# A change to a kernel

A Trainium2 kernel in Tile for eight cores. Each change is traced through the code before it is run; then its result is given, and at the end why.

## The inputs

From the reference program:

~~~python
kernel_name = 'mk_adj_preln_d2_adj_r2_1d5219'
_drawn_inputs = setup_float32
def setup_float32(seed: int=0):
    np.random.seed(seed)
    _w = jnp.asarray
    def _rec_inputs():
        import jax
        import jax.numpy as jnp
        _gk = jax.random.key(0)
        x = -0.0002928 + 1 * jax.random.normal(jax.random.fold_in(_gk, 1), (2048, 256), jnp.float32)
        _a = jax.random.bernoulli(jax.random.fold_in(_gk, 2), 0.0078125, (2048, 2048))
        _a = jnp.logical_or(_a, jnp.swapaxes(_a, -1, -2))
        _a = jnp.logical_or(_a, jnp.eye(2048, dtype=bool))
        _af = _a.astype(jnp.float32)
        _af = _af * jax.random.uniform(jax.random.fold_in(_gk, 3), (2048, 2048), jnp.float32, 0.05, 1000000000.0)
        adj = _af
        return (x, adj)
    x, adj = _rec_inputs()
    def _L0_gnn_setup():
        import jax, jax.numpy as jnp
        import numpy as np
        N_HEADS = 4
        N_HIDDEN = 256
        SLOPE = 0.01
        NEG = -1000000000.0
        key = jax.random.key(0)
        k1, k2, k3, k4 = jax.random.split(key, 4)
        N, F_IN = (4096, 256)
        h = jax.random.normal(k1, (N, F_IN), dtype=jnp.float32)
        W = jax.random.normal(k2, (F_IN, N_HIDDEN * N_HEADS), dtype=jnp.float32) * 0.05
        a = jax.random.normal(k3, (N_HEADS, 2 * N_HIDDEN, 1), dtype=jnp.float32) * 0.05
        adj_mat = jnp.where(jax.random.uniform(k4, (N, N)) < 0.01, 0.0, NEG).astype(jnp.float32)
        return {'h': h, 'adj_mat': adj_mat, 'W': W, 'a': a}
    _L0_gnn_all = _L0_gnn_setup()
    _L0_gnn_in = {k: v for k, v in _L0_gnn_all.items() if k in ('W', 'a')}
    del _L0_gnn_all
    def _L1_gnn_setup():
        import jax, jax.numpy as jnp
        import numpy as np
        N = 4096
        F_IN = 256
        F_OUT = 256
        DENSITY = 0.01
        key = jax.random.key(0)
        k_x, k_adj, k_w, k_b = jax.random.split(key, 4)
        input_features = jax.random.normal(k_x, (N, F_IN), dtype=jnp.float32)
        adj = (jax.random.uniform(k_adj, (N, N)) < DENSITY).astype(jnp.float32)
        idx = jnp.arange(N)
        adj = adj.at[idx, idx].set(1.0)
        W = jax.random.normal(k_w, (F_IN, F_OUT), dtype=jnp.float32) / np.sqrt(F_IN)
        b = jax.random.normal(k_b, (F_OUT,), dtype=jnp.float32) * 0.01
        return {'input_features': input_features, 'adj': adj, 'W': W, 'b': b}
    _L1_gnn_all = _L1_gnn_setup()
    _L1_gnn_in = {k: v for k, v in _L1_gnn_all.items() if k in ('W', 'b')}
    del _L1_gnn_all
    return {'x': x, 'adj': adj, 'L0_gnn_W': _L0_gnn_in['W'], 'L0_gnn_a': _L0_gnn_in['a'], 'L1_gnn_W': _L1_gnn_in['W'], 'L1_gnn_b': _L1_gnn_in['b']}
def setup_float32(seed=0):
    import zlib
    import numpy as np
    out = dict(_drawn_inputs(seed))
    spreads = {}
    factors = {'L1_gnn_b': 6.897}
    for name, (base, spread) in spreads.items():
        noise = np.random.default_rng([zlib.crc32(name.encode()), seed]).standard_normal(out[name].shape)
        drawn = base * np.exp(spread * noise) if base else spread * noise
        out[name] = jnp.asarray(drawn.astype(out[name].dtype))
    for name, factor in factors.items():
        out[name] = (out[name] * factor).astype(out[name].dtype)
    return out
def setup_inputs():
    return {k: jnp.asarray(v).astype(jnp.bfloat16) for k, v in setup_float32(0).items()}
~~~

## The kernel

This version passes the check below. Lines that stand in the diff are not repeated here, as marked.

~~~python
import concourse.bass as bass
import concourse.tile as tile
from concourse import mybir
from concourse.libnrt import PhysicalAddress
from concourse.replica_groups import get_dma_mask_from_physical, logical_to_physical_core_id
BF = mybir.dt.bfloat16
F16 = mybir.dt.float16
F32 = mybir.dt.float32
I32 = mybir.dt.int32
ALU = mybir.AluOpType
ACT = mybir.ActivationFunctionType
AX = mybir.AxisListType
GROUPS = [list(range(8))]
N = 2048
F = 256
# ... lines 16 to 26 stand in the diff
def rank_route(arm, src_rank, dst_rank):
    base = arm.logical - arm.logical % 8
    node = arm.node_id_4
    src = PhysicalAddress.from_phys(logical_to_physical_core_id(base + src_rank, node))
    dst = PhysicalAddress.from_phys(logical_to_physical_core_id(base + dst_rank, node))
    return dst.pnc, dst.rid, get_dma_mask_from_physical(src.phys, dst.phys)
def kernel(tc, ins, outs):
    nc = tc.nc
    x, adj, W, a = ins["x"], ins["adj"], ins["L0_gnn_W"], ins["L0_gnn_a"]
    W1, b1 = ins["L1_gnn_W"], ins["L1_gnn_b"]
    out = outs[0]
# ... lines 38 to 45 stand in the diff
        nc.sync.dma_start(out=a16[:], in_=a[:, :, :].flatten().rearrange("(r p) -> r p", p=128))
        Wt = sb.tile([128, 2, H * F], BF, name="Wt")
        for ft in range(2):
            nc.sync.dma_start(out=Wt[:, ft, :], in_=W[ft * 128 : (ft + 1) * 128, :])
        adjall = sb.tile([128, 2, N], BF, name="adjall")
        adjt = [[adjall[:, t, c * 1024 : (c + 1) * 1024] for c in range(2)] for t in range(2)]
        adjr = adj[:, :].rearrange("(p t) j -> p t j", t=2)
        for t, lo, hi in ((0, 0, 1024), (0, 1024, 2048), (1, 0, 1024), (1, 1024, 1536), (1, 1536, 2048)):
            nc.sync.dma_start(out=adjall[:, t, lo:hi], in_=adjr[:, t, lo:hi])
        W1t = sb.tile([128, 2, F], BF, name="W1t")
# ... lines 56 to 61 stand in the diff
            return src[t][r // 4][:, s : s + 255 : 2]
        nc.scalar.preload_act_table_set("natural_log_exp_and_others")
        identt = sb.tile([128, 128], BF, name="identt")
        nc.gpsimd.memset(identt[:], 0.0)
        nc.gpsimd.affine_select(
            out=identt[:], in_=identt[:], compare_op=ALU.not_equal, fill=1.0,
            base=0, pattern=[[-1, 128]], channel_multiplier=1,
        )
        ident = identt[:]
        ones = sb.tile([128, 256], BF, name="ones")
        nc.vector.memset(ones[:], 1.0)
        hone = ones[:, 0:1]
        epst = sb.tile([128, 1], F32, name="epst")
        nc.vector.memset(epst[:], 1e-5)
        mine = sb.tile([128, 2, FO], BF, name="mine")
        nc.vector.memset(mine[:, :, F:FO], float(H))
        every2 = [sb.tile([128, 8, F], BF, name=f"res{t}") for t in range(2)]
# ... lines 79 to 85 stand in the diff
            st = wk.tile([128, 6], F32, tag="bnst", name="bnst")
            nc.vector.bn_stats(st[:], s)
            mv = sb.tile([128, 2], F32, name=nm + "mv")
            nc.vector.bn_aggr(mv[:], st[:])
            return mv
        def ln_b(mv, nm):
            lnv = wk.tile([128, 1], F32, tag="lnv", name="lnv")
            nc.scalar.activation(lnv[:], mv[:, 1:2], ACT.Ln, bias=epst[:])
            rstd = sb.tile([128, 1], F32, name=nm + "rstd")
            nc.scalar.activation(rstd[:], lnv[:], ACT.Exp, scale=-0.5)
            return rstd
        def ln_relu_dve(d, s, mv, rstd):
            z = wk.tile([128, F], BF, tag="lnz", name="lnz")
            nc.vector.tensor_scalar(z[:], s, mv[:, 0:1], rstd[:], op0=ALU.subtract, op1=ALU.mult)
            nc.vector.tensor_scalar(d, z[:], 0.0, None, op0=ALU.max)
        def ln_nmr(mv, rstd, nm):
            nmr = sb.tile([128, 1], F32, name=nm + "nmr")
            nc.vector.scalar_tensor_tensor(
                nmr[:], in0=mv[:, 0:1], scalar=-1.0, in1=rstd[:], op0=ALU.mult, op1=ALU.mult
            )
            return nmr
        def ln_relu_act(d, s, rstd, nmr):
# ... lines 108 to 114 stand in the diff
            m = amx[t, 0]
            nc.vector.tensor_tensor(m[:], m[:], adjt[t][1][:, lo : lo + 512], op=ALU.max)
        diag = sb.tile([128, 2, 128], BF, name="diag")
        def amax_comb(t):
            m = amx[t, 0]
            nc.vector.tensor_tensor(m[:], m[:], amx[t, 1][:], op=ALU.max)
        def amax_fold(t, w_):
            m = amx[t, 0]
            nc.vector.tensor_tensor(m[:, 0:w_], m[:, 0:w_], m[:, w_ : 2 * w_], op=ALU.max)
        am = sb.tile([128, 2], F32, name="am")
        def amax_max(t, w_):
            nc.vector.tensor_reduce(
                am[:, t : t + 1], amx[t, 0][:, 0:w_], axis=AX.X, op=ALU.max, negate=True
            )
        def amax_diag(t):
            nc.gpsimd.tensor_scalar(diag[:, t, :], ident, am[:, t : t + 1], 1.0, op0=ALU.mult, op1=ALU.mult)
        def true_max_attention(sl):
            ds = bass.ds
            one = lambda nm, shape, dt=BF: sb.tile(shape, dt, name="tm_" + nm)
            Vs = one("Vs", [128, H, 8])
            v32 = V32[:].rearrange("p t h s -> p h s t")
            vview = Vs[:].rearrange("p h (l s t) -> p h l s t", l=2, s=2)
            nc.vector.tensor_copy(vview[:, :, 0], v32)
# ... lines 138 to 144 stand in the diff
            vh = one("vh", [128, 8])
            si = one("si", [128, 1], F32)
            hq = one("hq", [128, 2, 128])
            z = one("z", [128, 16, 128], F32)
            mx = one("mx", [128, 1], F32)
            zs = one("zs", [128, 1], F32)
            E = one("E", [128, 16, 128])
            Er = one("Er", [128, 128])
            ET = one("ET", [128, 128])
            o = one("o", [128, F])
            oT = one("oT", [128, 2, 128])
# ... lines 156 to 163 stand in the diff
            def close(k):
                nc.tensor.matmul(sl[k], lhsT=zero[:], rhs=zero[:], start=False, stop=True)
            def turn(k, src):
                nc.tensor.matmul(sl[k], lhsT=src, rhs=ident, start=True, stop=True)
            with tc.For_i(0, NT, 1) as q:
                nc.vector.tensor_copy(hr[:], hall[:, ds(q, 1), 0:F].rearrange("p o f -> p (o f)"))
                for ft in range(2):
                    turn(ft, hr[:, ft * 128 : (ft + 1) * 128])
                    nc.vector.tensor_copy(hTa[:, ft, ds(q, 1), :].rearrange("f o p -> f (o p)"), sl[ft])
# ... lines 173 to 180 stand in the diff
                    nc.vector.tensor_copy(wc[:], Wt[:, :, ds(h * F, F)])
                    for k in range(4):
                        c = k // 2 * 4 + k % 2
                        nc.tensor.matmul(
                            sl[0][:, 0:1], lhsT=hTt[:, k % 2, :], rhs=vh[:, c : c + 1], start=k == 0, stop=k == 3
                        )
                    nc.vector.tensor_copy(si[:], sl[0][:, 0:1])
                    with tc.For_i(0, NT, 1) as q:
                        nc.vector.tensor_copy(hq[:], hTa[:, :, ds(q, 1), :].rearrange("f k o p -> f k (o p)"))
                        for k in range(4):
                            c = k // 2 * 4 + 2 + k % 2
                            nc.tensor.matmul(
                                sl[0], lhsT=vh[:, c : c + 1].to_broadcast([128, 128]), rhs=hq[:, k % 2],
                                start=k == 0, stop=k == 3,
                            )
                        nc.vector.tensor_scalar(
                            z[:, ds(q, 1), :].rearrange("i o p -> i (o p)"), sl[0], si[:], None, op0=ALU.add
                        )
                    nc.vector.scalar_tensor_tensor(zf, in0=zf, scalar=0.01, in1=zf, op0=ALU.mult, op1=ALU.max)
                    nc.vector.tensor_tensor(z[:], z[:], at[:], op=ALU.add)
                    nc.vector.tensor_reduce(mx[:], zf, axis=AX.X, op=ALU.max, negate=True)
                    nc.scalar.activation(E[:].rearrange("i q p -> i (q p)"), zf, ACT.Exp, bias=mx[:], accum_out=zs[:])
                    nc.vector.tensor_scalar(zs[:], zs[:], float(H), None, op0=ALU.mult)
                    nc.vector.reciprocal(zs[:], zs[:])
                    init(1)
                    init(2)
                    with tc.For_i(0, NT, 1) as q:
                        nc.vector.tensor_copy(Er[:], E[:, ds(q, 1), :].rearrange("i o p -> i (o p)"))
                        nc.vector.tensor_copy(hr[:], hall[:, ds(q, 1), 0:F].rearrange("p o f -> p (o f)"))
                        turn(0, Er[:])
                        nc.vector.tensor_copy(ET[:], sl[0])
                        for k in range(2):
                            nc.tensor.matmul(
                                sl[1 + k], lhsT=ET[:], rhs=hr[:, k * 128 : (k + 1) * 128], start=False, stop=False
                            )
                    for k in range(2):
                        close(1 + k)
                        nc.vector.tensor_scalar(o[:, k * 128 : (k + 1) * 128], sl[1 + k], zs[:], None, op0=ALU.mult)
                    for k in range(2):
                        turn(3 * k, o[:, k * 128 : (k + 1) * 128])
                        nc.vector.tensor_copy(oT[:, k], sl[3 * k])
                    for c in range(2):
                        cs = slice(c * 128, (c + 1) * 128)
                        for k in range(2):
                            nc.tensor.matmul(sl[1 + c], lhsT=oT[:, k], rhs=wc[:, k, cs], start=k == 0, stop=k == 1)
                        acc_ = xa[:, ds(t, 1), cs].rearrange("i o f -> i (o f)")
                        nc.vector.tensor_tensor(acc_, acc_, sl[1 + c], op=ALU.add)
            nc.vector.tensor_copy(xt[:], xa[:])
            nc.vector.memset(Wt[:], 0.0)
        sched = tc.manual_schedule(
            engines={
                mybir.EngineType.PE, mybir.EngineType.Activation, mybir.EngineType.DVE, mybir.EngineType.Pool
            }
        )
        sched.__enter__()
        warmup(14)
        mv0 = ln_a(xt[:, 0, :], "l00")
        rs0 = ln_b(mv0, "l00")
# ... lines 239 to 245 stand in the diff
        z0 = [wk.tile([128, F], BF, tag="lnz", name="lnz") for t in range(2)]
        for t, (mv, rs) in enumerate(((mv0, rs0), (mv1, rs1))):
            nc.vector.tensor_scalar(z0[t][:], xt[:, t, :], mv[:, 0:1], rs[:], op0=ALU.subtract, op1=ALU.mult)
        for t in range(2):
            nc.vector.tensor_scalar(mine[:, t, 0:F], z0[t][:], 0.0, None, op0=ALU.max)
# ... lines 251 to 258 stand in the diff
            eng_copy(WT[ft][:, half * 4 : half * 4 + 4, :], p[:])
        w_trans(0, 0, nc.scalar.copy)
        w_trans(0, 1, nc.vector.tensor_copy)
        w_trans(1, 0, nc.scalar.copy)
        for t in range(2):
            for dt in range(2):
                nc.tensor.transpose(
# ... lines 266 to 280 stand in the diff
            nc.tensor.matmul(
                p[:], lhsT=ones[:, 0:128], rhs=diag[:, t : t + 1, :].to_broadcast([128, 4, 128]),
# ... lines 283 to 289 stand in the diff
                    nc.tensor.matmul(
                        pv[:, ft, h * 2 : h * 2 + 2], lhsT=WT[ft][:, h * 2 + dt, :], rhs=aTv[:, h, dt, :],
                        start=dt == 0, stop=dt == 1,
                    )
        amax_half(0, 0)
        g_trans(0, 0)
        vmm(0, range(H))
        vmm(1, (0, 1))
        g_trans(0, 1)
        vmm(1, (2, 3))
        amax_half(0, 1)
        V = sb.tile([128, 2, H, 2], BF, name="V")
        nc.scalar.copy(V[:].rearrange("p t h s -> p t (h s)"), pv[:])
        amax_comb(0)
        ssq = sb.tile([128, 1], BF, name="ssq")
        vsq = wk.tile([128, 16], F32, tag="vsq", name="vsq")
        with nc.allow_low_precision(reason="compared with a bound that has slack"):
# ... lines 307 to 313 stand in the diff
            for ft in range(2):
                nc.tensor.matmul(
                    pd[:, t, :], lhsT=hT[:, ft, t * 128 : (t + 1) * 128], rhs=V[:, ft, :, 1],
                    start=ft == 0, stop=ft == 1,
                )
        pq = bank([128, 1])
        nc.tensor.matmul(pq[:], lhsT=ones[:, 0:128], rhs=ssq[:], start=True, stop=True)
        amax_half(1, 0)
# ... lines 322 to 348 stand in the diff
            pS.append(p)
            for h2 in range(2):
                for ft in range(2):
                    h = hp * 2 + h2
                    nc.tensor.matmul(
                        p[:, h2, :], lhsT=V[:, ft, h, 0:1].to_broadcast([128, 128]), rhs=hT[:, ft, :],
                        start=ft == 0, stop=ft == 1,
# ... lines 356 to 454 stand in the diff
        rz = sb.tile([128, 2, H], F32, name="rz")
        Y = [sb.tile([128, H, F], BF, name=f"Y{t}") for t in range(2)]
# ... lines 457 to 468 stand in the diff
            pY[t, hp] = p
            for h2 in range(2):
                for ft in range(2):
                    nc.tensor.transpose(p[:, h2, ft, :], Y[t][:, hp * 2 + h2, ft * 128 : (ft + 1) * 128], ident)
        def ycopy(t, hp, act):
            dst = YT[t][:, hp * 2 : hp * 2 + 2]
            if act:
                nc.scalar.copy(dst, pY[t, hp][:])
            else:
                nc.vector.tensor_copy(dst, pY[t, hp][:])
        def resid(t):
            px[t] = bank([128, F], nm="px")
            nc.tensor.matmul(px[t][:], lhsT=ident, rhs=xt[:, t, :], start=True, stop=False)
        def proj(t, hp):
            for h in (2 * hp, 2 * hp + 1):
                for ft in range(2):
                    nc.tensor.matmul(
                        px[t][:], lhsT=YT[t][:, h, ft, :], rhs=Wt[:, ft, h * F : (h + 1) * F],
                        start=False, stop=h == H - 1 and ft == 1,
                    )
        mvs = {}
        def layer_norm(t, between=lambda: None):
            st = wk.tile([128, 6], F32, tag="bnst", name="bnst")
            nc.vector.bn_stats(st[:], px[t][:])
            between()
            mv = sb.tile([128, 2], F32, name=f"l1{t}mv")
            nc.vector.bn_aggr(mv[:], st[:])
            zp = wk.tile([128, F], F32, tag="zp", name="zp")
            nc.vector.tensor_scalar(zp[:], px[t][:], mv[:, 0:1], 0.0, op0=ALU.subtract, op1=ALU.max)
            mvs[t] = mv, zp
        def layer_out(cc, t):
            mv, zp = mvs[t]
            rs = ln_b(mv, f"l1{t}")
            nc.vector.tensor_scalar(h1[t][:], zp[:], rs[:], None, op0=ALU.mult)
# ... lines 503 to 520 stand in the diff
            dst = AT[:, jp * 2 : jp * 2 + 2, :]
            if act:
# ... lines 523 to 575 stand in the diff
            for jp in range(2, 8):
                a_trans(jp, jp % 2 == 0)
            for t, inc in ((0, inc0), (1, inc1)):
                cc.wait_inc(cc.sems[t], inc, acquire=[every1[t][:]])
            cc.wait_inc(cc.sems[2], incc, acquire=[cntr[:]])
        for w_ in (512, 256, 128):
            nc.vector.tensor_tensor(acc[:, :, 0:w_], acc[:, :, 0:w_], acc[:, :, w_ : 2 * w_], op=ALU.add)
        nc.vector.tensor_reduce(rows[:], acc[:, :, 0:128], axis=AX.X, op=ALU.add)
        deg = sb.tile([128, 2], F32, name="deg")
        nc.vector.tensor_reduce(deg[:], cntr[:].rearrange("p r t -> p t r"), axis=AX.X, op=ALU.add)
        rdeg = sb.tile([128, 2], F32, name="rdeg")
        nc.vector.reciprocal(rdeg[:], deg[:])
        Z = [bank([128, 2, 128], nm="Z") for t in range(2)]
        def z_part(tj, t, fts=(0, 1)):
            for ft in fts:
                for r in range(8):
                    nc.tensor.matmul(
                        Z[t][:, ft, :], lhsT=every1[tj][:, r, ft * 128 : (ft + 1) * 128],
                        rhs=AT[:, 2 * r + tj, t * 128 : (t + 1) * 128],
                        start=tj == 0 and r == 0 and ft == 0, stop=tj == 1 and r == 7 and ft == 1,
                    )
        z_part(0, 0)
        z_part(0, 1, (0,))
        z_part(1, 0)
        z_part(0, 1, (1,))
        ratio = sb.tile([128, 2], F32, name="ratio")
        nc.vector.tensor_tensor(ratio[:], rows[:], rdeg[:], op=ALU.mult)
        def x1b(t):
            nc.vector.scalar_tensor_tensor(
                x1[:, t, :], in0=b1t[:], scalar=ratio[:, t : t + 1], in1=x1[:, t, :], op0=ALU.mult, op1=ALU.add
            )
        x1b(0)
        with tc.collective(replica_groups=GROUPS, shared_outs=[e[:] for e in every2], sems=2, stream="g2") as cc:
            for t in range(2):
                Zb = sb.tile([128, 2, 128], BF, name=f"Zb{t}")
                nc.scalar.copy(Zb[:, 0, :], Z[t][:, 0, :])
                nc.vector.tensor_copy(Zb[:, 1, :], Z[t][:, 1, :])
                pz = bank([128, F])
                for ft in range(2):
                    nc.tensor.matmul(pz[:], lhsT=Zb[:, ft, :], rhs=W1t[:, ft, :], start=ft == 0, stop=ft == 1)
                nc.vector.scalar_tensor_tensor(
                    every2[t][:, 0, :], in0=pz[:], scalar=rdeg[:, t : t + 1], in1=x1[:, t, :],
                    op0=ALU.mult, op1=ALU.add,
                )
                if t == 0:
                    z_part(1, 1)
                    x1b(1)
            for arm in tc.SwitchCoreId([mybir.EngineType.Pool], n=128):
                rank = arm.logical % 8
                if rank:
                    pid, rid, mask = rank_route(arm, rank, 0)
                    for t in range(2):
                        cc.remote_dma(
                            every2[t][:, rank, :], every2[t][:, 0, :], remote_sem=cc.sems[t],
                            pid=pid, routing_id=rid, dma_engine_mask=mask,
                        )
                else:
                    cc.wait_entry_barrier(synchronizes=[])
                    total = sum(bin(rank_route(arm, r, 0)[2]).count("1") for r in range(1, 8))
                    for t in range(2):
                        cc.wait_inc(cc.sems[t], total, acquire=[every2[t][:]])
        sched.__exit__(None, None, None)
        outr = out[:, :].rearrange("(r p t) f -> p r t f", r=8, t=2)
        for t in range(2):
            nc.sync.dma_start(out=outr[:, :, t, :], in_=every2[t][:])
~~~

## The check

Each version is built for the chip and then run in the instruction-level simulator with its race detector on. The run must end, and the outputs must be finite and agree with the reference within bounds. A version can fail by a data race, a semaphore race, a deadlock, NaN or inf, wrong values, a read of memory that it has not written, or a refusal by the build. The simulator fills memory that was never written with NaN and refuses most reads of bytes that still belong to an earlier tile. Tile gives a tile its slot at its first write; tiles of one tag take their slots in the order in which the code first writes them, while other ready work may be reordered; a deadlock over slots is found when the kernel is built. The race detector takes semaphore waits and drains, with what follows from them, as order. Queue order serves between TensorE's matmuls and transposes, except in the row-tile case below; on another engine it does not order a compute instruction's write after an earlier compute instruction's read, whatever the distance. It also counts as data races, when nothing orders them, two engines on one PSUM bank and 32-partition quadrant, reads included; two matmuls from different row tiles of one tiling mode into one bank and quadrant; and two Pool instructions in which different Q7 cores both read or both write the same 16 partitions, the cores being counted from each operand's start partition. A wait on an engine's compute instruction covers its earlier compute instructions. Most reads of SBUF or PSUM bytes last written under another tensor's name are refused, padding included.

## Change 1, to the kernel above

~~~diff
--- before.py
+++ after.py
@@ -16,11 +16,12 @@
 H = 4
 NT = 16
 FO = F + 1
-VSQ_SAFE = (60.0 / 16.2) ** 2
-PROD = (
-    "uB0 uB1 uA0 uA1 pA0 uB2 pA1 uB3 uB4 pC0 uA2 pA2 uB5 pC1 uB6 uA3 pA3 uA4 pC2 pA4 pC3".split()
-)
-CONS = "B0 A0 B1 A1 B2 C0 B3 A2 B4 C1 B5 A3 B6 C2 A4 C3".split()
+VSQ_SAFE = (43.0 / 16.2) ** 2
+KINDS = "AABAABBABCCBBCBAAABBBABBBAABAAAA"
+ORDER = (
+    "u0 u2 u1 u3 u5 p0 p1 u4 p3 u6 p4 u8 u7 u11 p7 p9 u12 p10 u14 u15 u16 p15 u18 p13 u17 p16 u19 p17 u20 u22"
+    " E u21 u23 p21 Y u24 M0 u25 M1 u27 M2 u26 p25 M3 p26 u28 u29 p28 u30 p29 u31 p30 p31"
+).split()
 def input_shard_spec():
     core = ("core_a", "core_b", "hbm")
     return {"x": (core, None), "adj": (core, None)}
@@ -38,8 +39,8 @@
     with tc.sbuf_pool(name="sb", bufs=1) as sb, tc.psum_pool(name="ps", bufs=1) as ps, tc.sbuf_pool(
         name="wk", bufs=4
     ) as wk:
-        def bank(shape, dt=F32, nm="pw"):
-            return ps.tile(shape, dt, tag="b", bufs=8, name=nm)
+        def bank(shape, dt=F32, nm="pw", tag="x"):
+            return ps.tile(shape, dt, tag=tag, bufs=4, name=nm)
         xt = sb.tile([128, 2, F], BF, name="xt")
         nc.sync.dma_start(out=xt[:], in_=x[:, :].rearrange("(p t) f -> p t f", t=2))
         a16 = sb.tile([16, 128], BF, name="a16")
@@ -56,6 +57,8 @@
         nc.sync.dma_start(out=W1t[:], in_=W1[:, :].rearrange("(t p) f -> p t f", p=128))
         b1t = sb.tile([128, F], BF, name="b1t")
         nc.sync.dma_start(out=b1t[:], in_=b1[:].unsqueeze(0).to_broadcast([128, F]))
+        def j_tile(k):
+            return 2 * (k % 8) + k // 8
         def adj_block(src, t, jt):
             r = jt // 2
             s = (r % 4) * 256 + jt % 2
@@ -79,7 +82,7 @@
         for t in range(2):
             nc.gpsimd.memset(every2[t][:], 0.0)
         def warmup(n):
-            w_ = bank([128, 256], nm="warm")
+            w_ = bank([128, 256], nm="warm", tag="y")
             for _ in range(n):
                 nc.tensor.matmul(w_[:], lhsT=ones[:, 0:128], rhs=ones[:], start=True, stop=True)
         def ln_a(s, nm):
@@ -108,7 +111,7 @@
             nc.scalar.activation(d, s, ACT.Relu, bias=nmr[:], scale=rstd[:])
         amx = {}
         def amax_half(t, c):
-            m = wk.tile([128, 512], BF, tag=f"mx{c}", name="mx")
+            m = wk.tile([128, 512], BF, tag=f"mx{c}", bufs=2, name="mx")
             nc.vector.tensor_tensor(m[:], adjt[t][c][:, 0:512], adjt[t][c][:, 512:1024], op=ALU.max)
             amx[t, c] = m
         def amax_more(t, lo):
@@ -138,7 +141,7 @@
             nc.vector.tensor_tensor(vview[:, :, 1], v32, vview[:, :, 0], op=ALU.subtract)
             zero = one("zero", [128, 128])
             nc.vector.memset(zero[:], 0.0)
-            hTa = one("hTa", [128, 2, 16, 128])
+            hTa = AT[:].rearrange("p (k q) i -> p k (q i)", k=2).rearrange("p k (q i) -> p k q i", i=128)
             hr = one("hr", [128, F])
             hTt = one("hTt", [128, 2, 128])
             at = one("at", [128, 16, 128])
@@ -156,8 +159,10 @@
             wc = one("wc", [128, 2, F])
             xa = one("xa", [128, 2, F], F32)
             nc.vector.tensor_copy(xa[:], xt[:])
-            hall = every[:].rearrange("p r (t f) -> p (r t) f", t=2)
-            adjv = adjall[:].rearrange("i t (r p u) -> i t r u p", r=8, u=2)
+            hall = one("hall", [128, NT, F])
+            for u in range(2):
+                nc.vector.tensor_copy(hall[:, u * 8 : u * 8 + 8, :], every[0][u][:, :, 0:F])
+            adjv = adjall[:].rearrange("i t (r p u) -> i t u r p", r=8, u=2)
             zf = z[:].rearrange("i q p -> i (q p)")
             def init(k):
                 nc.tensor.matmul(sl[k], lhsT=zero[:], rhs=zero[:], start=True, stop=False)
@@ -173,8 +178,8 @@
             with tc.For_i(0, 2, 1) as t:
                 nc.vector.tensor_copy(hTt[:], hT[:, :, ds(t * 128, 128)])
                 nc.vector.tensor_copy(
-                    at[:].rearrange("i (r u) p -> i r u p", u=2),
-                    adjv[:, ds(t, 1)].rearrange("i o r u p -> i (o r) u p"),
+                    at[:].rearrange("i (u r) p -> i u r p", u=2),
+                    adjv[:, ds(t, 1)].rearrange("i o u r p -> i (o u) r p"),
                 )
                 with tc.For_i(0, H, 1) as h:
                     nc.vector.tensor_copy(vh[:], Vs[:, ds(h, 1), :].rearrange("p o f -> p (o f)"))
@@ -239,7 +244,7 @@
         mv1 = ln_a(xt[:, 1, :], "l01")
         rs1 = ln_b(mv1, "l01")
         aT = sb.tile([128, 16], BF, name="aT")
-        pa = bank([128, 16], BF)
+        pa = bank([128, 16], BF, tag="y")
         nc.tensor.transpose(pa[:], a16[:], ident[0:16, 0:16])
         nc.vector.tensor_copy(aT[:], pa[:])
         aTv = aT[:].rearrange("p (h s t) -> p h t s", h=H, s=2, t=2)
@@ -251,8 +256,8 @@
         WT = [sb.tile([128, 8, 128], BF, name=f"WT{ft}") for ft in range(2)]
         hT = sb.tile([128, 2, F], BF, name="hT")
         pT = bank([128, 2, F], BF)
-        def w_trans(ft, half, eng_copy):
-            p = bank([128, 4, 128], BF)
+        def w_trans(ft, half, eng_copy, tag="x"):
+            p = bank([128, 4, 128], BF, tag=tag)
             for c in range(4):
                 lo = (half * 4 + c) * 128
                 nc.tensor.transpose(p[:, c, :], Wt[:, ft, lo : lo + 128], ident)
@@ -266,15 +271,16 @@
                     pT[:, dt, t * 128 : (t + 1) * 128], mine[:, t, dt * 128 : (dt + 1) * 128], ident
                 )
         nc.vector.tensor_copy(hT[:], pT[:])
-        w_trans(1, 1, nc.scalar.copy)
+        w_trans(1, 1, nc.scalar.copy, "y")
         GT = sb.tile([128, NT, 2, 128], BF, name="GT")
+        AT = sb.tile([128, NT, F], BF, name="AT")
         pG = {}
-        def g_trans(t, q):
-            p = bank([128, 4, 128], nm="pG")
+        def g_trans(t, q, tag="y"):
+            p = bank([128, 4, 128], nm="pG", tag=tag)
             pG[t, q] = p
             for k in range(4):
                 nc.tensor.matmul(
-                    p[:, k, :], lhsT=adj_block(adjt, t, q * 4 + k), rhs=ident, start=k == 0, stop=False
+                    p[:, k, :], lhsT=adj_block(adjt, t, j_tile(q * 4 + k)), rhs=ident, start=k == 0, stop=False
                 )
         def g_exp(t, q):
             p = pG[t, q]
@@ -283,7 +289,7 @@
                 start=False, stop=True,
             )
             nc.scalar.activation(GT[:, q * 4 : q * 4 + 4, t, :], p[:], ACT.Exp)
-        pv = bank([128, 2, 2 * H])
+        pv = bank([128, 2, 2 * H], tag="y")
         def vmm(ft, heads):
             for h in heads:
                 for dt in range(2):
@@ -307,7 +313,7 @@
             nc.scalar.activation(vsq[:], pv[:].rearrange("p t c -> p (t c)"), ACT.Square, accum_out=ssq[:])
         V32 = sb.tile([128, 2, H, 2], F32, name="V32")
         nc.scalar.copy(V32[:].rearrange("p t h s -> p t (h s)"), pv[:])
-        gate = sb.tile([128, 3], F32, name="gate")
+        gate = sb.tile([128, 2], F32, name="gate")
         flag = sb.tile([1, 1], I32, name="flag")
         pd = bank([128, 2, H])
         for t in range(2):
@@ -322,27 +328,34 @@
         dmine = sb.tile([128, 2, H], F32, name="dmine")
         nc.vector.tensor_scalar(gate[:, 0:1], pq[:], VSQ_SAFE, None, op0=ALU.is_le)
         nc.vector.tensor_scalar(gate[:, 1:2], pq[:], VSQ_SAFE, -0.99, op0=ALU.is_le, op1=ALU.mult)
-        nc.gpsimd.tensor_scalar(gate[:, 2:3], gate[:, 0:1], 0.01, 1.0, op0=ALU.mult, op1=ALU.mult)
         amax_fold(0, 256)
         amax_more(1, 0)
         amax_fold(0, 128)
         nc.scalar.copy(dmine[:], pd[:])
+        vmine = sb.tile([128, 2, H], F32, name="vmine")
+        nc.scalar.activation(vmine[:], pd[:], ACT.Exp, scale=gate[:, 0:1])
         dall = sb.tile([128, 8, 8], F32, name="dall")
-        every = sb.tile([128, 8, 2 * FO], BF, name="every")
-        with tc.collective(
-            replica_groups=GROUPS, shared_outs=[dall[:], every[:]], sems=2, stream="gh"
-        ) as cc:
-            incs = [
-                cc.remote_dma_broadcast_einops(o_, i_, remote_sem=cc.sems[k], repeat="R p f -> S p R f")
-                for k, (o_, i_) in enumerate((
-                    (dall[:], dmine[:].rearrange("p t h -> p (t h)")),
-                    (every[:], mine[:].rearrange("p t f -> p (t f)")),
-                ))
-            ]
-            cc.wait_inc(cc.sems[0], incs[0], acquire=[dall[:]])
-            cc.wait_inc(cc.sems[1], incs[1], acquire=[every[:]])
+        hv = [[sb.tile([128, FO], BF, name=f"hv{h}{t}") for t in range(2)] for h in range(H)]
+        every = [[sb.tile([128, 8, FO], BF, name=f"ev{h}{t}") for t in range(2)] for h in range(H)]
+        cch = tc.collective(
+            replica_groups=GROUPS, shared_outs=[dall[:]] + [e[:] for eh in every for e in eh], sems=9, stream="gh"
+        )
+        cc = cch.__enter__()
+        arrivals = []
+        def share(dst, src):
+            k = len(arrivals)
+            inc = cc.remote_dma_broadcast_einops(dst, src, remote_sem=cc.sems[k], repeat="R p f -> S p R f")
+            arrivals.append((cc.sems[k], inc, dst))
+        def share_h(h, t):
+            nc.gpsimd.tensor_scalar(
+                hv[h][t][:], mine[:, t, :], vmine[:, t, h : h + 1], 1.0, op0=ALU.mult, op1=ALU.mult
+            )
+            share(every[h][t][:], hv[h][t][:])
+        share(dall[:], dmine[:].rearrange("p t h -> p (t h)"))
+        share_h(0, 0)
+        share_h(1, 0)
         C = sb.tile([128, H, F], BF, name="C")
-        S99 = sb.tile([128, H, F], F32, name="S99")
+        S99 = sb.tile([128, 2, F], F32, name="S99")
         pS = []
         for hp in range(2):
             p = bank([128, 2, F])
@@ -356,99 +369,73 @@
                     )
         g_trans(0, 2)
         g_trans(0, 3)
-        g_trans(1, 0)
-        g_trans(1, 1)
+        g_trans(1, 0, "x")
+        g_trans(1, 1, "x")
         amax_max(0, 128)
         amax_diag(0)
+        share_h(0, 1)
+        share_h(1, 1)
         amax_more(1, 512)
         amax_max(1, 512)
         amax_diag(1)
-        v = sb.tile([128, NT, H], F32, name="v")
-        w = sb.tile([128, NT, H], F32, name="w")
+        r = sb.tile([128, NT, H], F32, name="r")
         nd = sb.tile([128, NT, H], F32, name="nd")
         dv = dall[:].rearrange("p r (t h) -> p (r t) h", t=2)
-        for hp in range(2):
-            nc.scalar.activation(C[:, hp * 2 : hp * 2 + 2, :], pS[hp][:], ACT.Exp, scale=gate[:, 1:2])
-            if hp == 0:
-                nc.scalar.activation(v[:], dv, ACT.Exp, scale=gate[:, 0:1])
-                nc.scalar.activation(w[:], dv, ACT.Exp, scale=gate[:, 2:3])
-        g_exp(0, 0)
-        g_exp(0, 1)
-        g_exp(1, 0)
-        g_exp(1, 1)
-        for q in (2, 3):
-            g_trans(1, q)
-            g_exp(0, q)
-            g_exp(1, q)
-        nc.scalar.activation(S99[:], C[:], ACT.Ln)
-        dg = sb.tile([128, NT, H], F32, name="dg")
-        nc.gpsimd.tensor_scalar(dg[:], dv, gate[:, 0:1], 1.0, op0=ALU.mult, op1=ALU.mult)
+        nc.scalar.activation(C[:, 0:2, :], pS[0][:], ACT.Exp, scale=gate[:, 1:2])
+        nc.scalar.activation(r[:], dv, ACT.Exp, scale=gate[:, 1:2])
+        nc.scalar.activation(C[:, 2:4, :], pS[1][:], ACT.Exp, scale=gate[:, 1:2])
         nc.gpsimd.tensor_scalar(nd[:], dv, gate[:, 1:2], 1.0, op0=ALU.mult, op1=ALU.mult)
         nc.gpsimd.tensor_scalar(flag[:], gate[0:1, 0:1], 0.5, None, op0=ALU.is_lt)
-        jt_of = {name: i for i, name in enumerate(CONS)}
         Us, Ps = {}, {}
-        def u_dve(n):
-            jt = jt_of[n]
-            U = wk.tile([128, H, F], BF, tag="U", bufs=5, name="U")
-            for h in range(H):
+        def u_dve(i):
+            h0, jt = i // 16 * 2, j_tile(i % 16)
+            U = wk.tile([128, 2, F], BF, tag="U", bufs=8, name="U")
+            for h in range(2):
                 nc.vector.tensor_scalar(
-                    U[:, h, :], C[:, h, :], w[:, jt, h : h + 1], v[:, jt, h : h + 1], op0=ALU.mult, op1=ALU.max
+                    U[:, h, :], C[:, h0 + h, :], r[:, jt, h0 + h : h0 + h + 1], 1.0, op0=ALU.mult, op1=ALU.max
                 )
-            Us[n] = U
-        def u_act(n):
-            jt = jt_of[n]
-            U = wk.tile([128, H, F], BF, tag="UA", bufs=3, name="UA")
-            for h in range(H):
-                nc.scalar.activation(U[:, h, :], S99[:, h, :], ACT.Relu, bias=nd[:, jt, h : h + 1])
-            for h in range(H):
-                nc.scalar.activation(U[:, h, :], U[:, h, :], ACT.Exp, bias=dg[:, jt, h : h + 1])
-            Us[n] = U
-        def product(n, eng):
-            jt = jt_of[n]
-            P = wk.tile([128, H, F], BF, tag="P", bufs=8, name="P")
-            g = GT[:, jt : jt + 1].rearrange("p k t i -> p k (t i)")
-            eng.tensor_tensor(P[:], Us[n][:], g.to_broadcast([128, H, F]), op=ALU.mult)
-            Ps[n] = P
-        for n in CONS:
-            if n[0] == "C":
-                u_act(n)
-        for op in PROD:
-            n = op[1:]
-            if op[0] == "u":
-                u_dve(n)
+            Us[i] = U
+        def u_act(i):
+            h0, jt = i // 16 * 2, j_tile(i % 16)
+            U = wk.tile([128, 2, F], BF, tag="UA", bufs=3, name="UA")
+            for h in range(2):
+                nc.scalar.activation(
+                    U[:, h, :], S99[:, h, :], ACT.Relu, bias=nd[:, jt, h0 + h : h0 + h + 1]
+                )
+            nc.scalar.activation(U[:], U[:], ACT.Exp)
+            Us[i] = U
+        def product(i, eng):
+            P = wk.tile([128, 2, F], BF, tag="P", bufs=26, name="P")
+            g = GT[:, i % 16 : i % 16 + 1].rearrange("p k t i -> p k (t i)")
+            eng.tensor_tensor(P[:], Us[i][:], g.to_broadcast([128, 2, F]), op=ALU.mult)
+            Ps[i] = P
+        pending = [(2, 0), (3, 0), (2, 1), (3, 1)]
+        def dve_step(tok):
+            i = int(tok[1:])
+            if tok[0] == "M":
+                t, c = i // 2, i % 2
+                nc.vector.tensor_scalar(A[t][c][:], adjt[t][c], 0.0, None, op0=ALU.not_equal)
+                if c == 1:
+                    row_acc(t)
+            elif tok[0] == "p":
+                product(i, nc.vector)
             else:
-                product(n, nc.vector)
-            if n[0] == "B":
-                product(n, nc.gpsimd)
-        O = [[bank([128, 512], nm="O") for h in range(H)] for t in range(2)]
-        def attend(n, t):
-            jt = jt_of[n]
-            hj = every[:, jt // 2, (jt % 2) * FO : (jt % 2 + 1) * FO]
-            for h in range(H):
-                nc.tensor.matmul(
-                    O[t][h][:, 0:FO], lhsT=Ps[n][:, h, t * 128 : (t + 1) * 128], rhs=hj,
-                    start=jt == 0, stop=jt == NT - 1,
-                )
-        for n in CONS[:-3]:
-            for t in range(2):
-                attend(n, t)
-        for n in CONS[-3:]:
-            attend(n, 0)
-        for n in CONS[-3:-1]:
-            attend(n, 1)
+                u_dve(i)
+                if KINDS[i] == "B":
+                    product(i, nc.gpsimd)
+                    if pending:
+                        share_h(*pending.pop(0))
+        O = {}
+        def attend(i, h2, t):
+            h, k = i // 16 * 2 + h2, i % 16
+            nc.tensor.matmul(
+                O[h, t][:, 0:FO], lhsT=Ps[i][:, h2, t * 128 : (t + 1) * 128], rhs=every[h][k // 8][:, k % 8, :],
+                start=k == 0, stop=k == NT - 1,
+            )
         A = [[sb.tile([128, N // 2], BF, name=f"A{t}{c}") for c in range(2)] for t in range(2)]
-        def mask(t, c):
-            nc.vector.tensor_scalar(A[t][c][:], adjt[t][c], 0.0, None, op0=ALU.not_equal)
-        for t, c in ((0, 0), (0, 1), (1, 0)):
-            mask(t, c)
         acc = sb.tile([128, 2, N // 2], BF, name="acc")
         def row_acc(t):
             nc.gpsimd.tensor_tensor(acc[:, t], A[t][0][:], A[t][1][:], op=ALU.add)
-        row_acc(0)
-        unsafe = nc.values_load(
-            flag[:],
-            skip_runtime_bounds_check_because="a comparison wrote it",
-        )
         x1 = sb.tile([128, 2, F], F32, name="x1")
         h1 = [sb.tile([128, F], BF, name=f"h1{t}") for t in range(2)]
         every1 = [sb.tile([128, 8, F], BF, name=f"ev1{t}") for t in range(2)]
@@ -457,12 +444,12 @@
         YT = [sb.tile([128, H, 2, 128], BF, name=f"YT{t}") for t in range(2)]
         px = {}
         def recip(t, h):
-            nc.vector.reciprocal(rz[:, t, h : h + 1], O[t][h][:, F:FO])
+            nc.vector.reciprocal(rz[:, t, h : h + 1], O[h, t][:, F:FO])
         def evac(t, h):
             if h % 2 == 0:
-                nc.vector.tensor_scalar(Y[t][:, h, :], O[t][h][:, 0:F], rz[:, t, h : h + 1], None, op0=ALU.mult)
+                nc.vector.tensor_scalar(Y[t][:, h, :], O[h, t][:, 0:F], rz[:, t, h : h + 1], None, op0=ALU.mult)
             else:
-                nc.scalar.activation(Y[t][:, h, :], O[t][h][:, 0:F], ACT.Copy, scale=rz[:, t, h : h + 1])
+                nc.scalar.activation(Y[t][:, h, :], O[h, t][:, 0:F], ACT.Copy, scale=rz[:, t, h : h + 1])
         pY = {}
         def transp(t, hp):
             p = bank([128, 2, 2, 128], BF)
@@ -503,18 +490,17 @@
             return cc.remote_dma_broadcast_einops(
                 every1[t][:], h1[t][:], remote_sem=cc.sems[t], repeat="R p f -> S p R f"
             )
-        AT = sb.tile([128, NT, F], BF, name="AT")
-        pc = bank([128, 8, 2, 2], nm="pc")
+        pc = []
         def colcnt(half):
             for jp in range(half * 4, half * 4 + 4):
                 for k in range(2):
                     for t in range(2):
                         nc.tensor.matmul(
-                            pc[:, jp, k, t : t + 1], lhsT=adj_block(A, t, jp * 2 + k), rhs=hone,
+                            pc[0][:, jp, k, t : t + 1], lhsT=adj_block(A, t, jp * 2 + k), rhs=hone,
                             start=True, stop=True,
                         )
         def a_trans(jp, act):
-            p = bank([128, 2, 2, 128], BF)
+            p = bank([128, 2, 2, 128], BF, tag="y")
             for k in range(2):
                 for t in range(2):
                     nc.tensor.transpose(p[:, k, t, :], adj_block(A, t, jp * 2 + k), ident)
@@ -523,53 +509,106 @@
                 nc.scalar.copy(dst, p[:].rearrange("p k t i -> p k (t i)"))
             else:
                 nc.vector.tensor_copy(dst, p[:].rearrange("p k t i -> p k (t i)"))
+        for t, q in ((0, 0), (0, 1), (1, 0), (1, 1)):
+            g_exp(t, q)
+        nc.scalar.activation(S99[:], C[:, 0:2, :], ACT.Ln)
+        acts = [i for i, n in enumerate(KINDS) if n == "C"]
+        for q in (2, 3):
+            u_act(acts[q - 2])
+            g_trans(1, q)
+            g_exp(0, q)
+            g_exp(1, q)
+        for i in acts[2:]:
+            u_act(i)
+        cut_ = ORDER.index("E")
+        for tok in ORDER[:cut_]:
+            dve_step(tok)
+        for sem, inc, dst in arrivals:
+            cc.wait_inc(sem, inc, acquire=[dst])
+        cch.__exit__(None, None, None)
+        for h in range(2):
+            for t in range(2):
+                O[h, t] = bank([128, 512], nm="O")
+        for i, h2 in ((0, 0), (1, 0), (0, 1), (1, 1)):
+            for t in range(2):
+                attend(i, h2, t)
+        for i in range(2, 16):
+            for h2 in range(2):
+                for t in range(2):
+                    attend(i, h2, t)
+        for t in range(2):
+            for h in range(2, H):
+                O[h, t] = bank([128, 512], nm="O", tag="y")
+        def attends(i, ts=(0, 1)):
+            for h2 in range(2):
+                for t in ts:
+                    attend(i, h2, t)
+        for i in range(16, 20):
+            attends(i)
+        unsafe = nc.values_load(
+            flag[:],
+            skip_runtime_bounds_check_because="a comparison wrote it",
+        )
+        for h in (1, 0):
+            for t in range(2):
+                recip(t, h)
+        for t in range(2):
+            for h in range(2):
+                evac(t, h)
+        with tc.If(unsafe > 0):
+            true_max_attention([O[h, t][:, 384:512] for h in range(2) for t in range(2)])
+        transp(0, 0)
+        transp(1, 0)
+        ycopy(1, 0, True)
+        for tok in ORDER[cut_ + 1 :]:
+            if tok == "Y":
+                ycopy(0, 0, False)
+            else:
+                dve_step(tok)
+        attends(20)
+        attends(21)
+        for t in range(2):
+            resid(t)
+            proj(t, 0)
+        for i in range(22, 26):
+            attends(i)
+        for i in range(26, 32):
+            attends(i, (0,))
+        for i in range(26, 31):
+            attends(i, (1,))
         cnts = sb.tile([128, 8, 2], F32, name="cnts")
         cntr = sb.tile([128, 8, 2], F32, name="cntr")
         rows = sb.tile([128, 2], F32, name="rows")
         with tc.collective(
             replica_groups=GROUPS, shared_outs=[every1[0][:], every1[1][:], cntr[:]], sems=3, stream="g1"
         ) as cc:
-            for h in (1, 0, 3, 2):
+            for h in (3, 2):
                 recip(0, h)
-            for h in (0, 1, 2, 3):
+            for h in (2, 3):
                 evac(0, h)
-            mask(1, 1)
-            row_acc(1)
-            transp(0, 0)
             transp(0, 1)
-            ycopy(0, 0, False)
-            ycopy(0, 1, True)
-            attend(CONS[-1], 1)
-            with tc.If(unsafe > 0):
-                true_max_attention([O[1][h][:, 384:512] for h in range(H)])
-            resid(0)
-            proj(0, 0)
-            for h in (0, 1):
-                recip(1, h)
-            for h in (0, 1):
-                evac(1, h)
-            for h in (2, 3):
+            ycopy(0, 1, False)
+            attends(31, (1,))
+            proj(0, 1)
+            for h in (3, 2):
                 recip(1, h)
             for h in (2, 3):
                 evac(1, h)
-            transp(1, 0)
-            proj(0, 1)
-            ycopy(1, 0, True)
+            pc.append(bank([128, 8, 2, 2], nm="pc", tag="y"))
+            colcnt(0)
             transp(1, 1)
-            resid(1)
-            layer_norm(0, lambda: ycopy(1, 1, False))
-            colcnt(0)
-            proj(1, 0)
+            ycopy(1, 1, True)
+            layer_norm(0)
+            inc0 = layer_out(cc, 0)
+            colcnt(1)
             proj(1, 1)
-            inc0 = layer_out(cc, 0)
             a_trans(0, True)
             layer_norm(1)
             inc1 = layer_out(cc, 1)
             for t in range(2):
                 nc.scalar.copy(x1[:, t, :], px[t][:])
             a_trans(1, False)
-            colcnt(1)
-            nc.vector.tensor_reduce(cnts[:], pc[:], axis=AX.X, op=ALU.add)
+            nc.vector.tensor_reduce(cnts[:], pc[0][:], axis=AX.X, op=ALU.add)
             incc = cc.remote_dma_broadcast_einops(
                 cntr[:], cnts[:], remote_sem=cc.sems[2], rearrange="R p S f -> S p R f"
             )
~~~

### Trace

1. Hunks in the diff's order.
 - VSQ_SAFE drops to (43/16.2)²; KINDS and ORDER replace PROD and CONS.
 - `bank` gets tags "x" and "y" with 4 slots each, in place of one tag with 8; `warmup` and `pa` take "y".
 - `j_tile` reorders the key tiles; `mx` gets 2 bufs.
 - `true_max_attention`: `hTa` becomes a view of AT, `hall` becomes its own tile copied from `every[0][u]`, and `adjv`/`at` go to (u r) order.
 - `w_trans(1,1)`, `g_trans`, `pv`: tags; AT is created earlier.
 - `gate` shrinks to 2 columns; `vmine` is added.
 - Collective "gh": 9 semaphores, eight `every[h][t]`, eight `hv`, `share`, and an `arrivals` list; the two `wait_inc` lines are removed from here.
 - v, w, dg go and r comes; S99 covers two heads; U, UA, P are two-head tiles (8, 3, 26 bufs).
 - `dve_step`, `attend`, and the new tail; the waits on `arrivals` stand after `ORDER[:cut_]`.

2. KINDS and ORDER. B stands at 2, 5, 6, 8, 11, 12, 14, 18, 19, 20, 22, 23, 24, 27; C at 9, 10, 13; the rest are A. The u tokens cover every A and B, and the p tokens cover every A and C, each once. All C indices are below 16, so `h0` is 0 and `S99[:, h, :]` with two heads suffices. Closed.

3. Algebra. The leaky logit z is max(z, 0.01z) = z + max(0, −0.99z). With C = exp(−0.99s) and r = exp(−0.99d), U = max(C·r, 1), and exp(d) sits in `vmine`, which multiplies all 257 columns of `mine`, the count column included. The factor exp(s) cancels in the row division. The ACT form Exp(Relu(S99 + nd)) is the same value. The inputs give a V square sum near 256·8·0.0016 = 3.3, under 7.05, so the safe branch is expected.

4. Key order. `j_tile(k)` = 2(k%8) + k//8, so block r = k%8 and parity t = k//8. GT slot k holds that block, `attend` takes `every[h][k // 8][:, k % 8, :]`, and `r[:, jt, ...]` indexes "(r t)" = 2r+t. At k = 0, 9, 15: jt = 0, 3, 15, and the sides agree. In the exact branch `hall` uses u·8+r and `at` uses "(u r)", also consistent. There gate is 0, so vmine is 1 and `every[0]` holds plain `mine`.

5. PSUM tag y in order: warm, pa, W11, pG00, pv, pG01, pG02, pG03, pG12, pG13, four O, then pc and a_trans. Does pG03 block on pG00, whose release needs a later PE matmul? At that point pG00, pG01, pG02 are live and `pv` is released by the copies and Square on ACT, so a fourth slot is free. pG12 follows `g_exp` of (0,0) and (0,1). Closed.

6. PSUM tag x: W00, W01, W10, pT; then pd, pq, pS0, pS1; pG10 and pG11 take the slots of pd and pq, released by dmine/vmine and the gate comparisons. The four O of heads 0 and 1 follow C and `g_exp`. After the If come pY00, pY10, px0, px1, four in all. The later pY tiles follow `ycopy`. No cycle.

7. P slots: before E, 11 B products and 11 p products, 22 of 26. After E: P23, P21, P24, P27 make 26, and p25 is the 27th. It needs an early attend, and attends 0 to 19 are already ahead on PE with P tiles made before E. U with 8 slots: Pool drains the B tiles, whose GT comes from ACT, independent of later DVE work. Closed.

8. SBUF: `every` adds about 24.7 KiB, P 10, hv 4.1, hall 8; AT reuse saves 8, mx 4, UA 3, U 2, S99 2. A rough sum of the printed tiles is near 200 KiB against about 208 usable, not within 5 KiB, though unseen small tiles cannot be counted.

9. Semaphores: shares are dall, (0,0), (1,0), (0,1), (1,1), then four popped at u2, u5, u6, u8. That is 9, equal to `sems=9`, all issued before E. One semaphore serves each transfer.

10. Who writes `dall` before its first read? The only writer is `share(dall[:], dmine[:]...)`, a broadcast from every core. `share` only issues and appends `(cc.sems[k], inc, dst)`; it does not wait. The old code had `cc.wait_inc(cc.sems[0], incs[0], acquire=[dall[:]])` in front of the readers. That line is gone.

11. First readers: `nc.scalar.activation(r[:], dv, ACT.Exp, scale=gate[:, 1:2])` on ACT and `nc.gpsimd.tensor_scalar(nd[:], dv, ...)` on Pool. Both stand before `for sem, inc, dst in arrivals: cc.wait_inc(...)`, which comes only after every token up to E. Does any earlier wait cover them? The two `share_h` pairs in between only issue. The gate depends on pq and dmine on pd, both local, and neither says that seven other cores' bytes have landed. Nothing closes it.

12. Could issue order rescue the read? The Trainium skill's DMA page says that only the full completion count shows that data has landed, and DMA order gives nothing. The receiver's count is sems[0], not yet waited on. On ACT between dmine and r stand vmine and one 512-element Exp, about a microsecond, while a DMA's fixed cost is put at about 2 µs. So the read probably precedes arrival, and even if it came later, nothing would order it. `dall` has no printed memset, so the bytes read early would still hold the NaN fill.

13. The `every` tiles: PE reads them in `attend`, after the waits with `acquire=[dst]`. Ordered. `hall` reads `every[0][u]` later still. AT is written as `hTa` and read under its own name. Closed.

14. Ranking. Certain on every schedule: the remote writes into `dall` and the ACT and Pool reads of it have no order between them, the wait having moved behind both. The same fault may show as an unwritten read, depending on what is reported first. The unordered pair is taken as the likelier first report. The forecast is a data race on `dall`, with an unwritten read as the second possibility.

Verdict before the run: it fails with a data race (chance of passing: 7 in 100).

### Result

The version failed with a data race.

~~~text
concourse.bass_interp.WorkerRaceCondition: Worker process crashed during simulation: 3 (exit code 1), 8 (exit code 1)
Worker 3 raised bass_rust.RaceCondition: Multi-core race on dall_275: prior op issued by core 2, current op issued by core 2 (detected on core 2)
READ(dall_275) without proper synchronization with prior op WRITE(dall_275) that updates collective_0_88 to 2, but this READ only waited on collective_0_88 >= 0.
Prior Instruction I-295 :  PL RemoteDMABroadcastHostgenTriggerAnt wait:S[monotonic_255]>=R[Pool_monotonic_255_cnt] out=[dt.float32@dall_275_set:[[64, 128], [1, 64]]] in=[dt.float32@dmine_266_set:[[8, 128], [1, 8]]] contiguous_bytes=32 remote_sem=101 remote_sem_name=collective_0_88 local_sem_update=SyncUpdate(sync_type='semaphore', id=123, ant_name='DMAHOSTGEN1_88', update_mode='sem-add-imm', update_value=16, update_reg=None) src_stride_d=0 src_stride_i=262144 src_stride_j=0 dst_stride_s=32 dst_stride_i=262144 dst_stride_j=0 dim_i=128 dim_j=1 dst_shared=False cce=0 cce_dtype=0 replica_group_siz [cut]
Current Instruction I-344 : ACT Activation wait:S[DMAHOSTGEN1_88]>=16 out=[dt.float32@r_341_set:[[64, 128], [1, 64]]] in=[dt.float32@dall_275_set:[[64, 128], [1, 64]], 0, dt.float32@gate_255_set+1:[[2, 128], [1, 1]], 0] func=ActivationFunctionType.Exp  update:S[Activation_88]++1 layer=timed_kernel
Prior Instruction Traceback:
File "kernel.py", line 354, in kernel
share(dall[:], dmine[:].rearrange("p t h -> p (t h)"))
File "kernel.py", line 347, in share
inc = cc.remote_dma_broadcast_einops(dst, src, remote_sem=cc.sems[k], repeat="R p f -> S p R f")
~~~

## Trying a fix

Steps 10 to 12 found this: the ACT activation writing `r` reads `dall_275` having waited for `collective_0_88` only at 0, while core 2's own broadcast raises it to 2. `arrivals[0]` must be declared before both readers, `r` and `nd`, and only once.

~~~diff
--- before.py
+++ after.py
@@ -381,4 +381,5 @@
         r = sb.tile([128, NT, H], F32, name="r")
         nd = sb.tile([128, NT, H], F32, name="nd")
+        cc.wait_inc(arrivals[0][0], arrivals[0][1], acquire=[dall[:]])
         dv = dall[:].rearrange("p r (t h) -> p (r t) h", t=2)
         nc.scalar.activation(C[:, 0:2, :], pS[0][:], ACT.Exp, scale=gate[:, 1:2])
@@ -524,5 +525,5 @@
         for tok in ORDER[:cut_]:
             dve_step(tok)
-        for sem, inc, dst in arrivals:
+        for sem, inc, dst in arrivals[1:]:
             cc.wait_inc(sem, inc, acquire=[dst])
         cch.__exit__(None, None, None)
~~~

Both reads of `dall` now wait for the full count from all eight cores. The entry stays in `arrivals`, so `k = len(arrivals)` still gives nine distinct semaphores, and the loop declares only the other eight. The declaration itself holds no sends, and every core issues its `dall` broadcast before its Pool reader, so no cycle between cores appears. The remaining risk is a race or numerical fault in the long new tail that this one hid. Chance of passing: 82 in 100.

The patched version passed the check.

The patched version was not run on a chip. By step 3 the inputs are expected to take the safe branch, so the pass says little about `true_max_attention`. The patch cures the fault: `r` and `nd` now wait for every core's slice of `dall`. It adds no further order, since the other eight counts are still declared after `ORDER[:cut_]`, so nothing of the change is given up. The wait for `nd` was not tested apart from that for `r`.

## Why change 1 failed

By the tools' settled rule, `cc.wait_inc` as called here only declares a coming count, and of this core's reads and writes of the buffers in `acquire=` only the later ones wait for it. Before the change, `cc.wait_inc(cc.sems[0], incs[0], acquire=[dall[:]])` stood ahead of every reader of `dall` (`v`, `w`, `dg` and `nd`). The change moved the declaration behind `r` and `nd`, so neither waited for the count, and the message reports the read of `r` as having waited only for `collective_0_88 >= 0`.

On a chip this would be harmful too (not run): nothing makes `r` wait for seven peers' slices, so stale bytes can enter U.

The trace in hindsight. The forecast was right, and by the real cause: steps 10 and 11 decided it.

Step 8 is false in "about 24.7 KiB": eight tiles of 4112 bytes less the old 8224 make 24,672 bytes, 24.1 KiB. In the same step "hv 4.1" is 4112 bytes, 4.0 KiB. Its total "near 200 KiB" was a rough sum that, as it said, left small tiles out; the build went through.

Step 12's "the read probably precedes arrival" was a guess, and missed that I-344 waits for its own core's send, `S[DMAHOSTGEN1_88]>=16`. The result settles the doubt in step 14 between a race and an unwritten read.

To carry over. When a change moves a collective's `cc.wait_inc` later in the code, list every read and write of each `acquire=` buffer between the old place and the new. Such an access no longer waits for the announced count, so where it touches bytes that the peers push, something else must order it after those pushes; a wait for its own core's send does not.
